# A change to a kernel

A Trainium2 kernel in raw Bass. Each change is traced through the code before it is run; then its result is given, and at the end why.

## The inputs

From the reference program:

~~~python
kernel_name = 'mk_seq_postln_d2_jaxref_r4_341c7e'
~~~

The reference program's inputs, by name, type and shape:

~~~text
L0_attn_x: float32 [4, 512, 512]
L0_attn_qk_w: float32 [512, 512]
L0_attn_vg_w: float32 [1024, 512]
L0_attn_o_w: float32 [512, 512]
L0_attn_a_w: float32 [16, 512]
L0_attn_b_w: float32 [16, 512]
L0_attn_b_bias: float32 [16]
L0_attn_beta_bias: float32 [16]
L0_attn_A_log: float32 [16]
L0_attn_dt_bias: float32 [16]
L0_attn_q_conv_w: float32 [256, 1, 4]
L0_attn_k_conv_w: float32 [256, 1, 4]
L0_attn_v_conv_w: float32 [512, 1, 4]
L0_ffn_gate_weight: float32 [8, 512]
L0_ffn_gate_up_weights: float32 [8, 704, 512]
L0_ffn_down_weights: float32 [8, 512, 352]
L0_ffn_shared_gate_up: float32 [1408, 512]
L0_ffn_shared_down: float32 [512, 704]
L1_attn_in_proj_w: float32 [2048, 512]
L1_attn_conv_w: float32 [1024, 4]
L1_attn_conv_b: float32 [1024]
L1_attn_x_proj_w: float32 [160, 1024]
L1_attn_dt_proj_w: float32 [1024, 128]
L1_attn_dt_proj_b: float32 [1024]
L1_attn_A_log: float32 [1024, 16]
L1_attn_D: float32 [1024]
L1_attn_out_proj_w: float32 [512, 1024]
L1_ffn_W_up: float32 [2048, 512]
L1_ffn_W_gate: float32 [2048, 512]
L1_ffn_W_down: float32 [512, 2048]
~~~

## The kernel

This version passes the check below. Parts that the changes do not touch are left out, as marked.

~~~python
from contextlib import ExitStack
import numpy as np
import concourse.bass as bass
from concourse import mybir
F32 = mybir.dt.float32
F32R = mybir.dt.float32r
BF16 = mybir.dt.bfloat16
U32 = mybir.dt.uint32
ALU = mybir.AluOpType
ACT = mybir.ActivationFunctionType
AX_X = mybir.AxisListType.X
ds = bass.ds
P = 128
B, T, D = 4, 512, 512
KT = D // P
NTOK = B * T
H, DK, DV = 16, 16, 32
# ... lines 18 to 22 left out
NQKV = 8
# ... lines 24 to 26 left out
GUW = 2 * D + P
# ... lines 28 to 34 left out
WALL = WGU + 3 * D
DI, NS, DTR = 1024, 16, 128
NDT = DI // P
# ... lines 38 to 41 left out
EPS_RMS = float(np.finfo(np.float32).eps)
# ... lines 43 to 46 left out
    def link(self, ins):
        self.n += 1
        ins.then_inc(self.sem, 1)
        self.eng.wait_ge(self.sem, self.base + self.n)
def build(nc, a, out):
    ctx = ExitStack()
    with ctx:
        def sb(name, shape, dt=F32):
            return ctx.enter_context(nc.sbuf_tensor(name, shape, dt))
# ... lines 56 to 68 left out
        guh = [rview(at, 2 * D) for at in (37888, 38912, 33024, 34048)]
        gul = [rview(at, 2 * D) for at in (39936, 40960, 35072, 36096)]
        dnh = [rview(at, D) for at in (41984, 42496, 37120, 37632)]
        dnl = [rview(at, D) for at in (43008, 43520, 38144, 42496)]
# ... lines 73 to 88 left out
        ar = sb("arena", [P, 47104])
# ... lines 90 to 104 left out
        vtok = view(28672 + 6144, 2048, "p (t c) -> p t c", t=KT)
        EX = 36864
        acc = view(EX, 1024, "p (s t) -> p s t", s=2)
        qks = view(EX + 1024, 2048, "p (c t) -> p c t", c=4)
        sq = view(EX + 3072, 2048, "p (c t) -> p c t", c=4)
        gst = view(EX + 5120, 2048, "p (c t) -> p c t", c=4)
        vst = view(EX + 7168, 2048, "p (c t) -> p c t", c=4)
        rows = view(EX + 9216, 1024, "p (s t) -> p s t", s=2)
        PM = view(EX + 6144, 4096, "p (j l i) -> p j l i", j=CH, l=2 * TL)
        PT = view(12288, 4096, "p (j l i) -> p j l i", j=CH, l=2 * TL)
        ptmp = view(16384, 3600)
        KQX = view(EX, 4096, "p (s l w m) -> p s l w m", s=2, l=TL, w=2)
        KX, QX = KQX[:, :, :, 0], KQX[:, :, :, 1]
        TX = view(EX + 4096, 2048, "p (s l m) -> p s l m", s=2, l=TL)
        AX_ = view(EX + 6144, 2048, "p (s l m) -> p s l m", s=2, l=TL)
        KDX = view(EX + 8192, 2048, "p (s l m) -> p s l m", s=2, l=TL)
        tmpA = sb("tmpA", [P, 4, 512])
        dec = sb("dec", [P, 4, TL * NCH])
        bcol, nbg, gC, dcol = (dec[:, i].rearrange("p (l c) -> p l c", l=TL) for i in range(4))
        tA = tmpA[:].rearrange("p a t -> p (a t)")
        S = tA[:, 0:512].rearrange("p (s l v) -> p s l v", s=2, l=TL)
        R = tA[:, 512:1024].rearrange("p (s l v) -> p s l v", s=2, l=TL)
        Vn = tA[:, 1024:1536].rearrange("p (s l v) -> p s l v", s=2, l=TL)
        kst = tA[:, 1536:1792].rearrange("p (g m) -> p g m", g=HG)
        small = sb("small", [P, 64])
        cst = sb("cst", [P, a["cst"].shape[1]])
        c0 = [0]
        def const(n):
            c0[0] += n
            return cst[:, c0[0] - n:c0[0]]
        ident = const(P)
        selk = const(2 * 32).rearrange("p (c h) -> p c h", c=2)
        selkT = const(2 * P).rearrange("p (c m) -> p c m", c=2)
        bones = const(P)
        delta = const(T)
        smask = const(T)
        bmask = const(8)
        dl16 = const(CH * CH).rearrange("p (j i) -> p j i", j=CH)
# ... lines 143 to 149 stand in the diff
        malog = const(NDT * NS).rearrange("p (c n) -> p c n", c=NDT)
        epsc = sb("epsc", [P, 4])
        onesd = sb("onesd", [P, P])
        r_ix = sb("r_ix", [P, 4, 8], U32)
        dtb2 = sb("dtb2", [P, NDT])
# ... lines 155 to 161 stand in the diff
        w_exp = scratch("w_exp", (E, P, WGU))
        x_scr = scratch("x_scr", (NBLK * BLK, D))
        o_scr = scratch("o_scr", (NBLK * BLK, D))
        o_fm = scratch("o_fm", (B, H * DV, T))
        m_scr = scratch("m_scr", (P, TL * T))
        t_scr = scratch("t_scr", (P, TL * T))
        names = """consts xload wload conv_mm first_ok conv_ok qs_ok g_mm g_free g_out vt_out ab_mm gt_mm gt_a gt_d
        gt_row sq_ok nrm_mm std_ok rinv_ok bc_mm bc_used ab_used dch ach pch ini kx_ok g1_mm g_ev m_out
        m_in t_out t_in v_in pt_ok kx2_ok qx_ok tx_ok ax_ok kt_mm kdx_ok ks_mm r_ok tr_mm vn_ok st_mm
        s_ok o_mm o_ok osq_ok ostd_ok og_ok ms_mm kst_ok kst_mm xl_in on2 orv y_mm x_ok zr_out rl_out mk_ok sc_out gt_in0 gt_in1 ln_mean ln_c
        ln_c2 ln_sq ln_var ln_std ln_done out_done dvx lg_mm rt_d rt_a f_du f_g f_u
        f_s f_act xw_in cw_used c_mm c_first c_ok c_sil xp_mm xd_ok bc_out dt_mm dt_ok
        sp_a sp_d sp_f du_ok out_mm res_ok da_ok db_ok sc hc_ok red_mm ys_ok y_ok z_mm z_ok f_gh f_gs
        f_dh f_ds f_hh f_hl xh_ok xl_ok tw_in th_ok tl_ok ab_ok sum_mm sc_ok tq_ok t_g t_u t_s
        t_up t_act t_dn ach2 dch2 dch3""".split()
        names += [f"f_gin{i}" for i in range(4)] + [f"f_din{i}" for i in range(4)] + ["cw_in0", "cw_in1"] + [f"bc_in{q}" for q in range(2)]
        names += [f"o_out{b}" for b in range(B)] + ["ol_in0", "ol_in1"]
        s = {n: sem(n) for n in names}
        base = {}
        def renew(new, old, at):
            s[new], base[new] = s[old], at
        def wait(eng, name, n):
            eng.wait_ge(s[name], base[name] + n)
        for new, old, at in (
                ("xt_mm", "conv_mm", NQKV * B), ("xt_ok", "first_ok", NQKV * B), ("rk_mm", "gt_mm", B), ("sl_ok", "gt_row", B),
                ("rk_ini", "sq_ok", B), ("sh_mm", "nrm_mm", B), ("sx_ok", "std_ok", B), ("wh_ok", "rinv_ok", B),
                ("wl_ok", "bc_mm", 4 * B), ("bx_mm", "g_mm", 8 * B), ("bxh_ok", "ab_mm", 2 * B), ("bxl_ok", "gt_a", 2 * B),
                ("bg_mm", "gt_d", 2 * B), ("bu_mm", "qs_ok", NQKV * B), ("bs_ok", "kx_ok", NCH), ("ba_ok", "kx2_ok", NCH),
                ("bt_mm", "qx_ok", NCH), ("bah_ok", "tx_ok", NCH), ("bal_ok", "ax_ok", NCH), ("bd_mm", "ks_mm", NCH),
                ("bo_ok", "r_ok", 2 + NCH), ("cm_a", "tr_mm", NCH), ("cm_ok", "vn_ok", NCH), ("pad_ok", "st_mm", NCH), ("ct_mm", "kst_ok", NCH),
                ("cx_ok", "kst_mm", NCH),
                ("w_in0", "m_in", 256), ("w_in1", "t_out", 128), ("xr_in0", "xload", 64),
                ("xr_in1", "wload", 48), ("oo_out0", "g_out", 64), ("oo_out1", "vt_out", 64)):
            renew(new, old, at)
        lnsq = tmpA[:]
        lnstd = dec[:, 0:2].rearrange("p a t -> p (a t)")
        lnrs = dec[:, 2:4].rearrange("p a t -> p (a t)")
        ot = view(37888, 4096, "p (s k t) -> p s k t", s=2, k=KT)
# ... lines 200 to 203 left out
        gu = [view(at, 2 * D) for at in (25856, 26880, 27904, 28928, 29952, 30976)]
        dn = [view(at, D) for at in (29952, 30464, 30976, 31488, 32000, 32512)]
# ... lines 206 to 233 left out
        eid_i = sb("eid_i", [P, NBLK], U32)
# ... lines 235 to 246 left out
        spe = tmpA[:].rearrange("p c t -> p (c t)")
# ... lines 248 to 279 left out
        def root_act(act, q):
            act.wait_ge(s["ln_var"], q + 1)
            nc.scalar.activation(lnstd, psum[:, 7], ACT.Sqrt, bias=epsc[:, 1:2]).then_inc(s["ln_std"], 1)
# ... lines 283 to 285 left out
        def center_dve(dve, q):
            v = nc.vector
            xb = x[:, :, (q % B) * T:(q % B + 1) * T]
            dve.wait_ge(s["ln_mean"], q + 1)
            v.tensor_tensor(xb, xb, psum[:, 7].unsqueeze(1).broadcast_to([P, KT, T]), ALU.subtract).then_inc(s["ln_c"], 1)
# ... lines 291 to 296 left out
        def apply_scale_dve(dve, q):
            xb = x[:, :, (q % B) * T:(q % B + 1) * T]
            dve.wait_ge(s["ln_c2"], q + 1)
            nc.vector.tensor_tensor(xb, xb, lnrs.unsqueeze(1).broadcast_to([P, KT, T]), ALU.mult).then_inc(s["ln_done"], 1)
# ... lines 301 to 303 left out
        def mean_pe(pe, q):
            mm = nc.tensor.matmul
            pe.wait_ge(s["x_ok"], q + 1)
            xb = x[:, :, (q % B) * T:(q % B + 1) * T]
            for k in range(KT):
                ins = mm(psum[:, 7], onesd[:], xb[:, k], start=(k == 0), stop=(k == KT - 1))
# ... lines 310 to 317 left out
        def prepare_sync(sp, part):
            if part < 3:
                for k in range(8 * part, min(8 * part + 8, NBLK)):
                    sp.dma_start(x_scr[BLK * k:BLK * k + BLK].rearrange("(p r) c -> p r c", p=P),
                                 LT[:, 3].unsqueeze(1).broadcast_to([P, 2, D])).then_inc(s["zr_out"], 16)
            for e in range(2 * part, 2 * part + 2):
                f = FE * e
                while f < FE * (e + 1):
                    n = min(P - f % P, FE * (e + 1) - f)
                    to = w_exp[e].rearrange("p (q f) -> p q f", f=FE)[:, :, f - FE * e:f - FE * e + n]
                    at = a["gu0"][f // P][:, 0:2 * D].rearrange("p (q m) -> p q m", m=P)[:, :, f % P:f % P + n]
# ... lines 329 to 332 left out
        def moe_sync(sp):
            def shared(n):
# ... lines 335 to 337 left out
                elif n >= back:
                    sp.wait_ge(s["f_gs"], n - back + 1)
                sp.dma_start(gu[slot(n)], a["gu0"][EC + i][:, 0:2 * D]).then_inc(s[f"f_gin{u}"], 16)
# ... lines 341 to 343 left out
            def weights(k):
# ... lines 345 to 349 left out
                sp.dma_start(wraw[u][:, WGU:WGU + 2 * D].rearrange("p (j d) -> p j d", j=2),
                             dn_exp[ds(e, 1), 0:2 * P].rearrange("o (j p) d -> p (o j) d", p=P)).then_inc(s[f"w_in{u}"], 16)
                sp.dma_start(wraw[u][0:FT, WGU + 2 * D:WALL],
# ... lines 353 to 385 left out
        UN = 4 * NS
# ... lines 387 to 399 left out
        def scan_sync(sp):
# ... lines 401 to 412 left out
            def fill_bc(k):
                if k >= RING:
                    sp.wait_ge(s["hc_ok"], k - RING + 1)
                rows = bc_scr[k // UN].rearrange("(w n) t -> n w t", w=2)[unit(k % UN)[1]]
                sp.dma_start(BC[:, k % RING], rows.partition_broadcast(P)).then_inc(bc_in[k % RING][0], 16)
# ... lines 418 to 455 left out
        def moe_pool(pool):
# ... lines 457 to 459 left out
            for t in range(NT):
                wait(pool, "xt_ok", t + 1)
                for i in range(2):
                    at = bass.IndirectOffsetOnAxis(ap=slot_i[:, i * NT + t:i * NT + t + 1], axis=0)
# ... lines 464 to 466 left out
            def fetch(b):
                for t in range(4):
                    for i in range(2):
                        c = i * NT + 4 * b + t
                        at = bass.IndirectOffsetOnAxis(ap=slot_i[:, c:c + 1], axis=0)
# ... lines 472 to 510 left out
        def route_exp(act, b):
            act.wait_ge(s["rt_d"], b + 1)
            nc.scalar.activation(r_e, r_e, ACT.Exp).then_inc(s["rt_a"], 1)
        def moe_act(act):
            cp = nc.scalar.copy
            def silu(n):
# ... lines 517 to 519 left out
                nc.scalar.activation(hs[pair(n)], psum[:, 4], ACT.Silu).then_inc(s["f_s"], 1)
# ... lines 521 to 549 left out
            def silu_b(h):
# ... lines 551 to 553 left out
                nc.scalar.activation(hsil[:, h % 2], psum[:, G_BANK[h % 2], 0:FE], ACT.Silu).then_inc(s["bs_ok"], 1)
# ... lines 555 to 565 left out
            def scale_rows(i):
# ... lines 567 to 570 left out
                for w, o in ((0, ytk[:, t]), (1, G[b][:, t, 1])):
                    nc.scalar.activation(o, G[b][:, t, w], ACT.Identity, scale=wtop[:, w, i:i + 1]).then_inc(s["cm_a"], 1)
# ... lines 573 to 616 left out
        def scan_act(act):
            act.sem_inc(s["dt_ok"], 2)
            ch = Chain(act, s["ach2"])
            ch.link(nc.scalar.activation(negA2[:], malog.rearrange("p c n -> p (c n)"), ACT.Exp))
            ch.link(nc.scalar.mul(negA2[:], negA2[:], -1.0))
            ch.link(nc.scalar.mul(dtb2[:], mamc[:, :, 5], 2.0))
            def first_tap(b, c):
# ... lines 624 to 628 left out
                nc.scalar.activation(cacc[:, c % 2], psum[:, 4 + c % 2], ACT.Identity, scale=mamc[:, c, 3:4],
                                     bias=mamc[:, c, 4:5]).then_inc(s["c_first"], 1)
            def silu(b, c):
# ... lines 632 to 634 left out
                nc.scalar.activation(xs[:, b % 2, c], cacc[:, c % 2], ACT.Silu).then_inc(s["c_sil"], 1)
# ... lines 636 to 643 left out
            def dt_in(b, c0):
                for c in (c0, c0 + 1):
# ... lines 646 to 648 left out
                    nc.scalar.activation(dt[:, b % 2, c], psum[:, 4 + c % 2], ACT.Identity, bias=dtb2[:, c:c + 1]).then_inc(s["dt_ok"], 1)
            def exp_half(b, h):
# ... lines 651 to 653 left out
                ch.link(nc.scalar.activation(spe, dt[:, b % 2, 4 * h:4 * h + 4].rearrange("p c t -> p (c t)"), ACT.Abs))
                nc.scalar.activation(spe, spe, ACT.Exp, scale=-1.0).then_inc(s["sp_a"], 1)
            def log_half(b, h):
                act.wait_ge(s["sp_d"], 2 * b + h + 1)
                nc.scalar.activation(spu, spu, ACT.Ln).then_inc(s["sp_a"], 1)
            def decays(b, i):
# ... lines 660 to 662 left out
                for t in range(2):
# ... lines 664 to 666 left out
                    nc.scalar.activation(psum[:, 2 + t], dt[:, b % 2, j + t], ACT.Exp, scale=negA2[:, at:at + 1]).then_inc(s["da_ok"], 1)
# ... lines 668 to 733 left out
        def ternary_act(act):
# ... lines 735 to 737 left out
            for w in range(3):
                for h in range(4):
                    m = tgu[h][:, :, w] if w < 2 else tdn[h // 2][:, 4 * (h % 2):4 * (h % 2) + 4]
                    nc.scalar.activation(tg, m, ACT.Abs, accum_out=tsc[:, 4 * w + h:4 * w + h + 1]).then_inc(s["ab_ok"], 1)
# ... lines 742 to 744 left out
            def evac(n, u):
                act.wait_ge(s["t_act"], n + 1)
                act.wait_ge(s["t_g"], n + 1)
                nc.scalar.activation(ts[:, u % 2], psum[:, 4], ACT.Silu, scale=tsc[:, 15:16]).then_inc(s["t_s"], 1)
                act.wait_ge(s["t_u"], n + 1)
                nc.scalar.activation(tu[:, u % 2], psum[:, 5], ACT.Identity, scale=tsc[:, 16:17]).then_inc(s["t_up"], 1)
# ... lines 751 to 787 left out
        def slots_dve(dve, ch):
# ... lines 789 to 796 left out
            ch.link(v.tensor_scalar(tot_e, of_tile, float(D), None, ALU.mult))
# ... lines 798 to 820 left out
        def residual_only(dve, q):
            xb = x[:, :, (q % B) * T:(q % B + 1) * T]
            dve.wait_ge(s["y_mm"], q + 1)
            nc.vector.tensor_tensor(xb, xb, psum[:, 0:4], ALU.add).then_inc(s["x_ok"], 1)
        def moe_dve(dve, ch):
# ... lines 826 to 856 left out
            def add_shared(b):
                xb = x[:, :, b * T:(b + 1) * T]
# ... lines 859 to 861 left out
                v.tensor_tensor(xb, xb, psum[:, 0:4], ALU.add).then_inc(s["sx_ok" if b < B - 1 else "x_ok"], 1)
# ... lines 863 to 948 left out
        def residual_dve(dve, q):
            xb = x[:, :, (q % B) * T:(q % B + 1) * T]
            dve.wait_ge(s["y_mm"], q + 1)
            nc.vector.tensor_tensor(xb, xb, psum[:, 0:4], ALU.add).then_inc(s["x_ok"], 1)
            dve.wait_ge(s["x_ok"], q + 1)
            ln_dve(dve, q)
        def scan_dve(dve):
# ... lines 956 to 959 left out
            def conv(b, c):
                dve.wait_ge(s["c_first"], NDT * b + c + 1)
                o, ps = cacc[:, c % 2], psum[:, 4 + c % 2]
                for j in (1, 2, 3):
                    ins = v.scalar_tensor_tensor(out=o[:, j:], in0=ps[:, 0:T - j], scalar=mamc[:, c, 3 - j:4 - j],
# ... lines 965 to 996 left out
            def gate(b, c):
                xc, yc = xs[:, b % 2, c], dt[:, b % 2, c]
                dve.wait_ge(s["ys_ok"], NDT * b + c + 1)
                v.scalar_tensor_tensor(out=yc, in0=xc, scalar=mamd[:, c:c + 1], in1=yc, op0=ALU.mult,
# ... lines 1001 to 1004 left out
            def residual_tile(b, m):
                xb = x[:, m, b * T:(b + 1) * T]
# ... lines 1007 to 1010 left out
                v.tensor_tensor(xb, xb, psum[:, OUT_BANK[m]], ALU.add).then_inc(s["res_ok" if m < 3 else "x_ok"], 1)
# ... lines 1012 to 1060 left out
        def ternary_dve(dve):
# ... lines 1062 to 1066 left out
            ch.link(v.tensor_scalar(mean, mean, D / (F1 * D), EPS_T, ALU.mult, ALU.add))
# ... lines 1068 to 1092 left out
            def residual(b):
                q = 3 * B + b
                xb = x[:, :, b * T:(b + 1) * T]
                dve.wait_ge(s["y_mm"], q + 1)
                v.scalar_tensor_tensor(out=xb, in0=psum[:, 0:4], scalar=tsc[:, 17:18], in1=xb, op0=ALU.mult,
# ... lines 1098 to 1138 left out
        piece = ((P, 0, WGU // 2), (P, WGU // 2, WGU), (P, WGU, WGU + 2 * D), (FT, WGU + 2 * D, WALL))
        def moe_pe(pe):
# ... lines 1141 to 1177 left out
            def tile_in(t):
# ... lines 1179 to 1185 left out
                for k in range(KT):
                    ins = tr(psum[:, 7, k * P:(k + 1) * P], x[:, k, t * P:(t + 1) * P], ident)
# ... lines 1188 to 1195 left out
            def tokens_t(h):
# ... lines 1197 to 1203 left out
                for k in range(KT):
                    ins = tr(psum[:, 6, k * P:(k + 1) * P], xr[:, u, r, k * P:(k + 1) * P], ident)
                ins.then_inc(s["bx_mm"], 1)
            def gate_or_up_b(h, w):
# ... lines 1208 to 1214 left out
                elif h == 1:
# ... lines 1216 to 1226 left out
            def act_t(h):
# ... lines 1228 to 1233 left out
                for j in range(3):
                    ins = tr(psum[:, 7, j * P:(j + 1) * P], hact[:, h % 2, j * P:(j + 1) * P], ident)
                ins.then_inc(s["bt_mm"], 1)
            def down_b(h):
# ... lines 1238 to 1244 left out
                for j in range(3):
                    p, c, m = (P, P, FT)[j], WGU + D * j, slice(j * P, (j + 1) * P)
                    o, wh, wl = psum[:, 2 + h % 2], whi[u][0:p, c:c + D], wlo[u][0:p, c:c + D]
# ... lines 1248 to 1251 left out
            def combine_t(i):
# ... lines 1253 to 1258 left out
                for k in range(KT):
                    ins = tr(psum[:, 6, k * P:(k + 1) * P], ytk[:, t, k * P:(k + 1) * P], ident)
# ... lines 1261 to 1302 left out
        def scan_pe(pe):
            mm = nc.tensor.matmul
            pe.wait_ge(s["xw_in"], 32)
            def proj(kind, b, c, bank, done):
                n = slot_of(kind, b) + c // 2
                pe.wait_ge(s[f"cw_in{n % 2}"], 16 * (n // 2 + 1))
                for k in range(KT):
                    at = ((c % 2) * KT + k) * P
                    ins = mm(psum[:, bank], cw[:, n % 2, at:at + P], x[:, k, b * T:(b + 1) * T], start=(k == 0), stop=(k == KT - 1))
                ins.then_inc(s[done], 1)
                if c % 2:
                    pe.wait_ge(s[done], NDT * b + c + 1)
                    pe.sem_inc(s["cw_used"], 1)
            def x_tile(b, c):
# ... lines 1317 to 1325 left out
                proj("x", b, c, 4 + c % 2, "c_mm")
# ... lines 1327 to 1352 left out
            def sums(b, i):
# ... lines 1354 to 1357 left out
                for t in range(2):
                    ins = mm(psum[:, t], ident, dB[:, k % 4, t], start=(n == 0), stop=(n == NS - 1))
                ins.then_inc(s["red_mm"], 1)
            def z_tile(b, c):
# ... lines 1362 to 1365 left out
                proj("z", b, c, 4 + c % 2, "z_mm")
# ... lines 1367 to 1474 left out
        def _(sp):
# ... lines 1476 to 1481 left out
            for b in range(B):
                prepare_sync(sp, b)
                sp.wait_ge(s["g_free"], 2 + 8 * b + 4)
                sp.dma_start(g_scr[b], gst.rearrange("p c t -> p (c t)")).then_inc(s["g_out"], 16)
                sp.wait_ge(s["g_free"], 2 + 8 * b + 8)
                sp.dma_start(v_tok[b].rearrange("(t p) c -> p t c", p=P), vtok).then_inc(s["vt_out"], 16)
            sp.wait_ge(s["vt_out"], 16 * B)
            for hg in range(HG):
                for h in range(8):
                    c = (hg * 8 + h) * DV
                    sp.dma_start(V16[16 * h:16 * h + 16, hg],
# ... lines 1493 to 1517 left out
        def _(pool):
# ... lines 1519 to 1522 left out
            nc.gpsimd.memset(onesd[:], 1.0 / D).then_inc(s["ini"], 1)
            nc.gpsimd.memset(LT[:, 3], 0.0).then_inc(s["ini"], 1)
            pool.wait_ge(s["consts"], 16)
            pool.wait_ge(s["bc_used"], 4 + 4 * B)
            pool.wait_ge(s["qs_ok"], NQKV * B)
            pool.wait_ge(s["g_out"], 16 * B)
            pool.wait_ge(s["vt_out"], 16 * B)
            def expand(dst, src, i, done):
                nc.gpsimd.tensor_tensor(dst.rearrange("p l (h j) -> p l h j", h=8),
                                        src[:, :, ds(i * CH, CH)].unsqueeze(2).broadcast_to([P, TL, 8, CH]),
                                        bmask.unsqueeze(1).unsqueeze(3).broadcast_to([P, TL, 8, CH]),
                                        ALU.mult).then_inc(done, 1)
            with pool.Fori(0, NCH // 2) as half:
                for u in range(2):
                    c = 2 * half
                    pool.wait_ge(s["g1_mm"], c + u + 1)
                    expand(KX[:, u], KQ[:, 0], c + u, s["kx_ok"])
            pool.wait_ge(s["g1_mm"], 2 + NCH)
            with pool.Fori(0, NCH // 2) as half:
                for u in range(2):
                    c = 2 * half
                    pool.wait_ge(s["kt_mm"], c + u + 1)
                    pool.wait_ge(s["r_ok"], c + u + 2)
                    expand(KX[:, u], KQ[:, 0], c + u, s["kx2_ok"])
                    pool.wait_ge(s["o_mm"], c + u + 1)
                    expand(QX[:, u], QT, c + u, s["qx_ok"])
            for b in range(B):
                u = b % 2
                pool.wait_ge(s[f"ol_in{u}"], 32 * (b // 2 + 1))
                if b == 1:
                    route_consts_pool(pool)
                nc.gpsimd.tensor_tensor(gl[:, u], gl[:, u], ot[:, u], ALU.mult).then_inc(s["og_ok"], 1)
            moe_pool(pool)
            scan_pool(pool)
            ternary_pool(pool)
        @block.scalar
        def _(act):
            ch = Chain(act, s["ach"])
            act.wait_ge(s["ini"], 4)
            act.sem_inc(s["o_ok"], 2)
            act.wait_ge(s["consts"], 16)
# ... lines 1564 to 1571 stand in the diff
                    if c < NQKV:
# ... lines 1573 to 1592 stand in the diff
                        act.wait_ge(s["conv_ok"], 2 + NQKV * b + c)
                        dst = qks[:, c - 1] if c <= 4 else vst[:, c - 5]
                        nc.scalar.activation(dst, acc[:, (c - 1) % 2], ACT.Silu).then_inc(s["qs_ok"], 1)
# ... lines 1596 to 1618 stand in the diff
                    act.wait_ge(s["ks_mm"], c + u + 1)
                    nc.scalar.copy(kst, psum[:, u, 0:HG * P].rearrange("p (g m) -> p g m", g=HG)).then_inc(s["kst_ok"], 1)
                    act.wait_ge(s["tr_mm"], c + u + 1)
                    nc.scalar.copy(Vn[:, u], psum[:, 6, 256:512].rearrange("p (l v) -> p l v", l=TL)).then_inc(s["vn_ok"], 1)
            def o_square(b):
                act.wait_ge(s[f"ol_in{b % 2}"], 32 * (b // 2 + 1))
                if b:
                    act.wait_ge(s["ms_mm"], 4 * b)
                nc.scalar.activation(osq, ot[:, b % 2], ACT.Square).then_inc(s["osq_ok"], 1)
            def o_root(b):
                if b:
                    act.wait_ge(s["on2"], 4 * b)
                for j in range(4):
                    act.wait_ge(s["ms_mm"], 4 * b + j + 1)
                    nc.scalar.activation(ostd[:, j], psum[:, 4 + j % 2], ACT.Sqrt, bias=epsc[:, 2:3]).then_inc(s["ostd_ok"], 1)
            o_square(0)
            o_root(0)
            for b in range(B):
                if b + 1 < B:
                    o_square(b + 1)
                    o_root(b + 1)
                if b:
                    route_exp(act, b - 1)
                square_act(act, b)
                root_act(act, b)
            route_exp(act, B - 1)
            moe_act(act)
            scan_act(act)
            ternary_act(act)
        @block.vector
        def _(dve):
            ch = Chain(dve, s["dch"])
            v = nc.vector
            gt = [gst[0:H, i] for i in range(4)]
            dve.wait_ge(s["consts"], 16)
            dve.sem_inc(s["conv_ok"], 2)
            dve.sem_inc(s["tl_ok"], 2)
            dve.sem_inc(s["bc_used"], 4)
            dve.sem_inc(s["ab_used"], 2)
            dve.sem_inc(s["g_ev"], 2)
            dve.sem_inc(s["kdx_ok"], 1)
            dve.sem_inc(s["r_ok"], 2)
            for b in range(B):
# ... lines 1662 to 1686 stand in the diff
                    dve.wait_ge(s["bc_mm"], 4 * b + i + 1)
                    dst = KQ[:, 1 - i // 2, (i % 2) * B + b]
                    v.scalar_tensor_tensor(out=dst, in0=qks[:, i], scalar=SCALE if i < 2 else 1.0,
                                           in1=psum[:, (i + 1) % 2], op0=ALU.mult, op1=ALU.mult).then_inc(s["bc_used"], 1)
                dve.wait_ge(s["bc_used"], 4 + 4 * (b + 1))
                if b == 3:
                    dve.wait_ge(s["zr_out"], 16 * NBLK)
                for hg in range(HG):
                    l = hg * B + b
                    dve.wait_ge(s["ab_mm"], 2 * b + hg + 1)
                    pa, pb = psum[:, 2], psum[:, 3]
                    a0, a1, gm, t3 = (tmpA[:, i] for i in range(4))
                    ch.link(v.tensor_tensor(a0, pa, smask, ALU.mult))
                    ch.link(v.tensor_tensor(a1, pa, a0, ALU.subtract))
                    ch.link(v.tensor_tensor_scan(LT[:, l], a0, delta, 0.0, ALU.mult, ALU.add))
                    ch.link(v.tensor_tensor_scan(gm, a0, a1, 0.0, ALU.mult, ALU.add))
                    ch.link(v.tensor_tensor(QT[:, l], KQ[:, 1, l], gm, ALU.mult))
                    ch.link(v.tensor_tensor(t3, gm, delta, ALU.mult))
                    c3 = "p (c i) -> p c i"
                    ch.link(v.tensor_reduce(nbg[:, l], t3.rearrange(c3, i=CH), AX_X, ALU.add))
                    ch.link(v.tensor_tensor(t3, pb, delta, ALU.mult))
                    ch.link(v.tensor_reduce(bcol[:, l], t3.rearrange(c3, i=CH), AX_X, ALU.add))
                    ch.link(v.scalar_tensor_tensor(out=nbg[:, l], in0=nbg[:, l], scalar=-1.0, in1=bcol[:, l],
                                                   op0=ALU.mult, op1=ALU.mult))
                    ch.link(v.tensor_tensor(LTB[:, l], LT[:, l], delta, ALU.subtract))
                    ch.link(v.tensor_copy(gC[:, l], gm.rearrange(c3, i=CH)[:, :, CH - 1]))
                    ch.link(v.tensor_copy(dcol[:, l], LT[:, l].rearrange(c3, i=CH)[:, :, CH - 1]))
                    v.tensor_tensor(LTB[:, l], LTB[:, l], pb, ALU.mult).then_inc(s["ab_used"], 1)
            dve.wait_ge(s["ab_used"], 2 + 2 * B)
            with dve.Fori(0, NCH // 2) as half:
                for u in range(2):
                    c = 2 * half
                    dve.wait_ge(s["g1_mm"], 2 + c + u + 1)
                    g = psum[:, u, 0:256].rearrange("p (l i) -> p l i", l=TL)
                    v.tensor_tensor(MT[:, :, ds((c + u) * CH, CH)], g[:, :, 0:CH], LTB[:, :, ds((c + u) * CH, CH)], ALU.mult)
                    v.tensor_tensor(AT[:, :, ds((c + u) * CH, CH)], g[:, :, CH:2 * CH], LT[:, :, ds((c + u) * CH, CH)],
                                    ALU.mult).then_inc(s["g_ev"], 1)
            dve.wait_ge(s["v_in"], 256)
            ch.link(v.tensor_tensor(V, V, bcol.unsqueeze(3).broadcast_to([P, TL, NCH, DV]), ALU.mult))
            dve.wait_ge(s["g_out"], 16 * B)
# ... lines 1727 to 1771 left out
                    dve.wait_ge(s["orv"], 4 * b + j + 1)
                    v.tensor_tensor(ot[:, b % 2, j], ostd[:, j], gl[:, b % 2, j], ALU.mult).then_inc(s["on2"], 1)
            gated(0)
            for b in range(B):
                if b + 1 < B:
                    gated(b + 1)
                if b == 0:
                    dve.wait_ge(s["xl_in"], 32)
                residual_only(dve, b)
                if b:
                    route_dve(dve, b - 1, ch)
                center_dve(dve, b)
                scale_dve(dve, b)
            route_dve(dve, B - 1, ch)
            moe_dve(dve, ch)
            scan_dve(dve)
            ternary_dve(dve)
        @block.tensor
        def _(pe):
            mm = nc.tensor.matmul
            pe.wait_ge(s["consts"], 16)
            pe.wait_ge(s["wload"], 48)
            pe.sem_inc(s["g1_mm"], 2)
            pe.sem_inc(s["o_mm"], 2)
            pe.sem_inc(s["kt_mm"], 2)
            pe.sem_inc(s["cw_used"], 2)
            pe.sem_inc(s["red_mm"], 4)
            pe.sem_inc(s["t_dn"], 4)
            for b in range(B):
                pe.wait_ge(s["xload"], 64)
                xb = xin[:, :, b * T:(b + 1) * T]
                def proj(c, bank, done):
                    for k in range(KT):
                        ins = mm(psum[:, bank], wproj[:, c, k], xb[:, k], start=(k == 0), stop=(k == KT - 1))
                    ins.then_inc(done, 1)
                def spread(hg):
                    if hg == 0:
                        pe.wait_ge(s["gt_row"], b + 1)
# ... lines 1810 to 1849 stand in the diff
                    mm(psum[:, bank], pace_l, pace_r, start=True, stop=True)
            pe.wait_ge(s["ab_used"], 2 + 2 * B)
            pace(2, 16)
            with pe.Fori(0, NCH // 2) as half:
                for u in range(2):
                    c = 2 * half
                    pe.wait_ge(s["kx_ok"], c + u + 1)
                    pe.wait_ge(s["g_ev"], c + u + 1)
                    for l in range(TL):
                        if l in (2, 4, 6):
                            pace(2, 1)
                        ins = mm(psum[:, u, l * 32:(l + 1) * 32], KX[:, u, l], KQ[:, :, l, ds((c + u) * CH, CH)], start=True, stop=True)
                    ins.then_inc(s["g1_mm"], 1)
            with pe.Fori(0, NCH // 2) as half:
                for u in range(2):
                    c = 2 * half
                    i = c + u
                    pe.wait_ge(s["kx2_ok"], i + 1)
                    pe.wait_ge(s["s_ok"], i + 1)
                    for l in range(TL):
                        q = DV * (l % B)
                        ins = mm(psum[q:q + DV, u, l // B * P:(l // B + 1) * P], S[:, u, l], KX[:, u, l], start=True, stop=True)
                    ins.then_inc(s["ks_mm"], 1)
                    def keys_t(ls):
                        for l in ls:
                            ins = nc.tensor.transpose(psum[:, 4 + l // 4, (l % 4) * P:(l % 4 + 1) * P], KX[:, u, l], ident)
                        return ins
                    pe.wait_ge(s["kdx_ok"], i + 1)
                    keys_t(range(4))
                    pe.wait_ge(s["kst_ok"], i + 1)
                    for g in range(HG):
                        ins = nc.tensor.transpose(psum[:, 6, g * P:(g + 1) * P], kst[:, g], ident)
                    ins.then_inc(s["kst_mm"], 1)
                    keys_t(range(4, TL)).then_inc(s["kt_mm"], 1)
                    pace(u, 1)
                    pe.wait_ge(s["r_ok"], 2 + i + 1)
                    pe.wait_ge(s["tx_ok"], i + 1)
                    for l in range(TL):
# ... lines 1888 to 1924 left out
                if b:
                    logits_pe(pe, b - 1)
                mean_pe(pe, b)
                pace(0, 11)
                var_pe(pe, b)
            logits_pe(pe, B - 1)
            moe_pe(pe)
            scan_pe(pe)
            ternary_pe(pe)
def kernel(**inp):
    import concourse.bacc as bacc
    from concourse.bass_utils import run_bass_kernel_spmd as run
    g = {k: np.asarray(v) for k, v in inp.items()}
    f = np.float32
    def tiles(w):
        r, c = w.shape
        return np.ascontiguousarray(w.reshape(r // P, P, c // P, P).transpose(3, 0, 2, 1))
    def lhs(w):
        return np.ascontiguousarray(w.T.reshape(w.shape[1] // P, P, w.shape[0]).transpose(1, 0, 2))
    def flat(v):
        return v.reshape(P, -1)
    p = np.arange(P)
    tok = np.arange(T)
    selk = np.zeros((P, 2, 32), f)
    selkT = np.zeros((P, 2, P), f)
    for c in range(2):
        for h in range(8):
            selk[16 * h:16 * h + 16, c, 8 * c + h] = 1
            for r in (0, 32):
                selkT[r + 8 * c + h, c, 16 * h:16 * h + 16] = 1
    delta = (p[:, None] % CH == tok[None] % CH).astype(f)
    bones = (p[:, None] // DV == p[None] // DV).astype(f) * f(1 / DV)
    smask = np.broadcast_to((tok % CH != 0).astype(f), (P, T))
    bmask = (p[:, None] // CH == np.arange(8)[None]).astype(f)
    dl16 = np.broadcast_to(np.eye(CH, dtype=f).reshape(1, -1), (P, CH * CH))
    iota8 = np.broadcast_to(np.arange(E, dtype=f), (P, E))
    conv = np.concatenate([g["L0_attn_q_conv_w"], g["L0_attn_k_conv_w"], g["L0_attn_v_conv_w"]])[:, 0]
    convw = conv.reshape(NQKV, P, 4).transpose(1, 0, 2)
# ... lines 1963 to 1975 stand in the diff
        "wproj": tiles(np.concatenate([g["L0_attn_qk_w"], g["L0_attn_vg_w"]])),
        "wo": lhs(g["L0_attn_o_w"]),
    }
    gu_w = g["L0_ffn_gate_up_weights"]
    sh = g["L0_ffn_shared_gate_up"]
    fs = sh.shape[0] // 2
    rows_all = NC0 * P
    gate = np.zeros((rows_all, D), f)
    up = np.zeros((rows_all, D), f)
    down = np.zeros((rows_all, D), f)
    gate[:E * FE] = gu_w[:, :FE].reshape(E * FE, D)
    up[:E * FE] = gu_w[:, FE:].reshape(E * FE, D)
    down[:E * FE] = g["L0_ffn_down_weights"].transpose(0, 2, 1).reshape(E * FE, D)
    gate[E * FE:E * FE + fs] = sh[:fs]
    up[E * FE:E * FE + fs] = sh[fs:]
    down[E * FE:E * FE + fs] = g["L0_ffn_shared_down"].T
    def gate_up(gt, upw, n):
        t = np.stack([gt.reshape(n, P, KT, P), upw.reshape(n, P, KT, P)])
        return t.transpose(1, 4, 3, 0, 2)
    gu0 = np.zeros((NC0, P, GUW), f)
    gu0[:, :, :2 * D] = gate_up(gate, up, NC0).reshape(NC0, P, 2 * D)
    own = np.minimum(np.arange(rows_all) // FE, E).reshape(NC0, P)
    for e in range(E + 1):
        gu0[:, e, 2 * D:] = own == e
    wu, wg, wd = g["L1_ffn_W_up"], g["L1_ffn_W_gate"], g["L1_ffn_W_down"]
    gu1 = np.stack([wu.reshape(NC1, P, KT, P), wg.reshape(NC1, P, KT, P)]).transpose(4, 1, 0, 3, 2).reshape(P, -1)
    dn1 = np.ascontiguousarray(wd.T).reshape(NC1, P, D).transpose(1, 0, 2).reshape(P, -1)
    arrays.update({
        "gu0": gu0,
        "dn0": down.reshape(NC0, P, D),
        "inw": tiles(g["L1_attn_in_proj_w"]).reshape(P, 8, 1024),
        "outw": lhs(g["L1_attn_out_proj_w"]).reshape(P, NDT, KT, P).transpose(0, 2, 1, 3).reshape(P, KT, 1024),
        "xpw": lhs(g["L1_attn_x_proj_w"]),
        "dtw": lhs(g["L1_attn_dt_proj_w"]).reshape(P, DI),
        "gu1": gu1,
        "dn1": dn1,
    })
    nc = bacc.Bacc("TRN2", target_bir_lowering=False, num_devices=1)
    arrays = {n: np.ascontiguousarray(v) for n, v in arrays.items()}
# ... lines 2015 to 2020 left out
    return np.ascontiguousarray(y.transpose(2, 1, 0)).reshape(B, T, D)
~~~

## The check

Each version is built for the chip and then run in the instruction-level simulator with its race detector on. The run must end, and the outputs must be finite and agree with the reference within bounds. A version can fail by a data race, a semaphore race, a deadlock, NaN or inf, wrong values, a read of memory that it has not written, or a refusal by the build. The simulator fills memory that was never written with NaN and refuses most reads of bytes that still belong to an earlier tile.

## Change 1, to the kernel above

~~~diff
--- before.py
+++ after.py
@@ -143,7 +143,7 @@
         iota8 = const(8)
         convw = const(NQKV * 4).rearrange("p (c j) -> p c j", c=NQKV)
         hp = const(4)
-        wab = const(KT * 32).rearrange("p (k m) -> p k m", k=KT)
+        wab = const(KT * 48).rearrange("p (k m) -> p k m", k=KT)
         gw = const(KT * E).rearrange("p (k e) -> p k e", k=KT)
         mamc = const(NDT * 6).rearrange("p (c j) -> p c j", c=NDT)
         mamd = const(NDT)
@@ -155,7 +155,7 @@
         negA2 = sb("negA2", [P, NDT * NS])
         tsc = sb("tsc", [P, 24])
         negA = sb("negA", [H, 1])
-        bb = sb("bb", [H, 1])
+        bb = sb("bb", [48, 1])
         psum = ctx.enter_context(nc.psum_tensor("psum", [P, 8, 512], F32))
         g_scr = scratch("g_scr", (B, P, 4 * T))
         v_tok = scratch("v_tok", (B, T, H * DV))
@@ -1564,8 +1564,7 @@
             act.sem_inc(s["g_free"], 2)
             ch.link(nc.scalar.activation(small[0:H, 0:1], hp[0:H, 3:4], ACT.Exp))
             ch.link(nc.scalar.mul(negA[:], small[0:H, 0:1], -1.0))
-            ch.link(nc.scalar.activation(bb[:], hp[0:H, 1:2], ACT.Identity, bias=hp[0:H, 2:3]))
-            rw = rows[0:H]
+            ch.link(nc.scalar.activation(bb[32:48], hp[32:48, 1:2], ACT.Identity, bias=hp[32:48, 2:3]))
             gt = [gst[0:H, i] for i in range(4)]
             for b in range(B):
                 for c in range(NQKV + 1):
@@ -1573,20 +1572,8 @@
                         act.wait_ge(s["conv_mm"], NQKV * b + c + 1)
                         if c >= 2 or b:
                             act.wait_ge(s["qs_ok"], NQKV * b + c - 1)
-                        nc.scalar.activation(acc[:, c % 2], psum[:, 6 + c % 2], ACT.Identity,
+                        nc.scalar.activation(acc[:, c % 2], psum[:, 4 + c % 4], ACT.Identity,
                                              scale=convw[:, c, 3:4]).then_inc(s["first_ok"], 1)
-                    if c == 2:
-                        act.wait_ge(s["gt_mm"], b + 1)
-                        if b:
-                            act.wait_ge(s["g_out"], 16 * b)
-                            act.wait_ge(s["ab_mm"], 2 * b)
-                        ch.link(nc.scalar.activation(rw[:, 1], psum[0:H, 3], ACT.Sigmoid, bias=bb[:]))
-                        ch.link(nc.scalar.activation(gt[0], psum[0:H, 2], ACT.Identity, bias=hp[0:H, 0:1]))
-                        ch.link(nc.scalar.activation(gt[1], gt[0], ACT.Abs))
-                        nc.scalar.activation(gt[1], gt[1], ACT.Exp, scale=-1.0).then_inc(s["gt_a"], 1)
-                    if c == 3:
-                        act.wait_ge(s["gt_d"], 2 * b + 1)
-                        nc.scalar.activation(gt[3], gt[2], ACT.Ln).then_inc(s["gt_a"], 1)
                     if c:
                         if c == 1 and b:
                             act.wait_ge(s["bc_used"], 4 + 4 * b)
@@ -1596,23 +1583,35 @@
                     if c == 4:
                         act.wait_ge(s["qs_ok"], NQKV * b + 4)
                         nc.scalar.activation(sq, qks, ACT.Square).then_inc(s["sq_ok"], 1)
+                        act.wait_ge(s["gt_mm"], b + 1)
+                        if b:
+                            act.wait_ge(s["g_out"], 16 * b)
+                            act.wait_ge(s["ab_mm"], 2 * b)
+                        ch.link(nc.scalar.activation(rows[32:48, 1], psum[32:48, 2], ACT.Sigmoid, bias=bb[32:48]))
+                        ch.link(nc.scalar.activation(gt[0], psum[0:H, 2], ACT.Identity, bias=hp[0:H, 0:1]))
+                        ch.link(nc.scalar.activation(gt[1], gt[0], ACT.Abs))
+                        nc.scalar.activation(gt[1], gt[1], ACT.Exp, scale=-1.0).then_inc(s["gt_a"], 1)
                     if c == 5:
-                        act.wait_ge(s["gt_d"], 2 * b + 2)
-                        nc.scalar.activation(rw[:, 0], gt[0], ACT.Exp, scale=negA[:]).then_inc(s["gt_row"], 1)
+                        act.wait_ge(s["gt_d"], 2 * b + 1)
+                        nc.scalar.activation(gt[3], gt[2], ACT.Ln).then_inc(s["gt_a"], 1)
                     if c == 6:
                         act.wait_ge(s["nrm_mm"], b + 1)
                         if b:
                             act.wait_ge(s["ab_used"], 2 + 2 * b)
                         nc.scalar.activation(tmpA[0:64, 3], psum[0:64, 0], ACT.Sqrt, bias=epsc[0:64, 0:1]).then_inc(s["std_ok"], 1)
+                    if c == 7:
+                        act.wait_ge(s["gt_d"], 2 * b + 2)
+                        nc.scalar.activation(rows[0:H, 0], gt[0], ACT.Exp, scale=negA[:]).then_inc(s["gt_row"], 1)
+                act.wait_ge(s["gt_row"], b + 1)
                 for i in range(4):
                     act.wait_ge(s["g_mm"], 8 * b + i + 1)
-                    nc.scalar.activation(gst[:, i], psum[:, 4 + i % 2], ACT.Silu).then_inc(s["g_free"], 1)
+                    nc.scalar.activation(gst[:, i], psum[:, 4 + i], ACT.Silu).then_inc(s["g_free"], 1)
                 if b:
                     act.wait_ge(s["vt_out"], 16 * b)
                 for i in range(4):
                     act.wait_ge(s["g_mm"], 8 * b + 4 + i + 1)
                     nc.scalar.copy(vtok[:, :, i * P:(i + 1) * P],
-                                   psum[:, 4 + i % 2].rearrange("p (t c) -> p t c", t=4)).then_inc(s["g_free"], 1)
+                                   psum[:, 4 + i].rearrange("p (t c) -> p t c", t=4)).then_inc(s["g_free"], 1)
             with act.Fori(0, NCH // 2) as half:
                 for u in range(2):
                     c = 2 * half
@@ -1662,25 +1661,25 @@
                 for c in range(NQKV):
                     dve.wait_ge(s["first_ok"], NQKV * b + c + 1)
                     o = acc[:, c % 2]
-                    ps = psum[:, 6 + c % 2]
+                    ps = psum[:, 4 + c % 4]
                     for j in (1, 2, 3):
                         ins = v.scalar_tensor_tensor(out=o[:, j:], in0=ps[:, 0:T - j], scalar=convw[:, c, 3 - j:4 - j],
                                                      in1=o[:, j:], op0=ALU.mult, op1=ALU.add)
                         if j < 3:
                             ch.link(ins)
                     ins.then_inc(s["conv_ok"], 1)
-                    if c == 1:
+                    if c == 5:
                         dve.wait_ge(s["gt_a"], 2 * b + 1)
                         v.tensor_scalar(gt[2], gt[1], 1.0, None, ALU.add).then_inc(s["gt_d"], 1)
                         dve.wait_ge(s["gt_d"], 2 * b + 1)
                         ch.link(v.scalar_tensor_tensor(out=gt[1], in0=gt[2], scalar=-1.0, in1=gt[1], op0=ALU.add, op1=ALU.subtract))
-                    if c == 2:
+                        ch.link(v.tensor_scalar(rows[32:48, 1], rows[32:48, 1], 2.0, None, ALU.mult))
+                    if c == 6:
                         dve.wait_ge(s["gt_a"], 2 * b + 2)
                         ch.link(v.tensor_tensor(gt[3], gt[3], gt[1], ALU.subtract))
                         v.scalar_tensor_tensor(out=gt[0], in0=gt[0], scalar=0.0, in1=gt[3], op0=ALU.max,
                                                op1=ALU.add).then_inc(s["gt_d"], 1)
-                        ch.link(v.tensor_scalar(rows[0:H, 1], rows[0:H, 1], 2.0, None, ALU.mult))
-                    if c == 5:
+                    if c == 7:
                         dve.wait_ge(s["std_ok"], b + 1)
                         v.reciprocal(tmpA[0:64, 2], tmpA[0:64, 3]).then_inc(s["rinv_ok"], 1)
                 for i in range(4):
@@ -1810,40 +1809,55 @@
                     else:
                         pe.wait_ge(s["ab_used"], 2 + 2 * b + 1)
                     mm(psum[:, 2], selkT[0:H, hg], rows[0:H, 0], start=True, stop=True)
-                    mm(psum[:, 3], selkT[0:H, hg], rows[0:H, 1], start=True, stop=True).then_inc(s["ab_mm"], 1)
+                    mm(psum[:, 3], selkT[32:48, hg], rows[32:48, 1], start=True, stop=True).then_inc(s["ab_mm"], 1)
+                def ring_wait(j):
+                    if j >= 12:
+                        pe.wait_ge(s["g_free"], 2 + 8 * b + j - 12 + 1)
+                    elif j >= 4:
+                        pe.wait_ge(s["conv_ok"], 2 + NQKV * b + j - 4 + 1)
+                    elif b:
+                        pe.wait_ge(s["g_free"], 2 + 8 * b - 4 + j + 1)
+                def gate_tile(i):
+                    ring_wait(NQKV + i)
+                    proj(NQKV + i, 4 + i, s["g_mm"])
+                def values_t(i):
+                    ring_wait(NQKV + 4 + i)
+                    pe.wait_ge(s["qs_ok"], NQKV * b + 4 + i + 1)
+                    for t in range(KT):
+                        ins = nc.tensor.transpose(psum[:, 4 + i, t * P:(t + 1) * P], vst[:, i, t * P:(t + 1) * P], ident)
+                    ins.then_inc(s["g_mm"], 1)
+                def inverse_norms(i):
+                    if i >= 2:
+                        pe.wait_ge(s["bc_used"], 4 + 4 * b + i - 1)
+                    r = 32 * (i // 2)
+                    mm(psum[:, (i + 1) % 2], selkT[r:r + 32, i % 2], tmpA[r:r + 32, 2], start=True, stop=True).then_inc(s["bc_mm"], 1)
                 for c in range(NQKV):
-                    pe.wait_ge(s["conv_ok"], NQKV * b + c + 1)
-                    proj(c, 6 + c % 2, s["conv_mm"])
-                    if c == 1:
+                    ring_wait(c)
+                    proj(c, 4 + c % 4, s["conv_mm"])
+                    if c == 3:
                         pe.wait_ge(s["ab_used"], 2 + 2 * b)
-                        for w in range(2):
-                            for k in range(KT):
-                                ins = mm(psum[0:H, 2 + w], wab[:, k, w * H:(w + 1) * H], xb[:, k], start=(k == 0), stop=(k == KT - 1))
+                        for k in range(KT):
+                            ins = mm(psum[0:48, 2], wab[:, k], xb[:, k], start=(k == 0), stop=(k == KT - 1))
                         ins.then_inc(s["gt_mm"], 1)
-                    if c == 5:
+                    if c == 6:
                         pe.wait_ge(s["sq_ok"], b + 1)
                         pe.wait_ge(s["bc_used"], 4 + 4 * b)
                         for i in range(4):
                             ins = mm(psum[32 * (i // 2):32 * (i // 2) + 32, 0], selk[:, i % 2], sq[:, i], start=(i % 2 == 0), stop=(i % 2 == 1))
                         ins.then_inc(s["nrm_mm"], 1)
+                gate_tile(0)
+                gate_tile(1)
                 pe.wait_ge(s["rinv_ok"], b + 1)
+                inverse_norms(0)
+                inverse_norms(1)
+                gate_tile(2)
+                inverse_norms(2)
+                inverse_norms(3)
+                spread(0)
+                gate_tile(3)
                 for i in range(4):
-                    if i >= 2:
-                        pe.wait_ge(s["bc_used"], 4 + 4 * b + i - 1)
-                    r = 32 * (i // 2)
-                    mm(psum[:, (i + 1) % 2], selkT[r:r + 32, i % 2], tmpA[r:r + 32, 2], start=True, stop=True).then_inc(s["bc_mm"], 1)
-                spread(0)
-                for i in range(4):
-                    pe.wait_ge(s["g_free"], 8 * b + i + 1)
-                    proj(NQKV + i, 4 + i % 2, s["g_mm"])
-                    if i == 2:
-                        spread(1)
-                for i in range(4):
-                    pe.wait_ge(s["g_free"], 8 * b + 4 + i + 1)
-                    pe.wait_ge(s["qs_ok"], NQKV * b + 4 + i + 1)
-                    for t in range(KT):
-                        ins = nc.tensor.transpose(psum[:, 4 + i % 2, t * P:(t + 1) * P], vst[:, i, t * P:(t + 1) * P], ident)
-                    ins.then_inc(s["g_mm"], 1)
+                    values_t(i)
+                spread(1)
             pace_l, pace_r = ident.bitcast(BF16)[:, 0:P], delta.bitcast(BF16)[:, 0:T]
             def pace(bank, n):
                 for _ in range(n):
@@ -1963,13 +1977,14 @@
     hp = np.zeros((P, 4), f)
     for i, n in enumerate(("L0_attn_dt_bias", "L0_attn_b_bias", "L0_attn_beta_bias", "L0_attn_A_log")):
         hp[:H, i] = g[n]
+        hp[32:32 + H, i] = g[n]
     mamc = np.concatenate([g["L1_attn_conv_w"], g["L1_attn_conv_b"][:, None], g["L1_attn_dt_proj_b"][:, None]],
                           axis=1).reshape(NDT, P, 6).transpose(1, 0, 2)
     mamd = g["L1_attn_D"].reshape(NDT, P).T
     malog = g["L1_attn_A_log"].reshape(NDT, P, NS).transpose(1, 0, 2)
     cst = np.concatenate([flat(np.ascontiguousarray(v)) for v in (
         np.eye(P, dtype=f), selk, selkT, bones, delta, smask, bmask, dl16, iota8, convw, hp,
-        lhs(np.concatenate([g["L0_attn_a_w"], g["L0_attn_b_w"]])), lhs(g["L0_ffn_gate_weight"]), mamc, mamd, malog)], axis=1)
+        lhs(np.concatenate([g["L0_attn_a_w"], np.zeros((16, D), f), g["L0_attn_b_w"]])), lhs(g["L0_ffn_gate_weight"]), mamc, mamd, malog)], axis=1)
     arrays = {
         "cst": cst,
         "x": lhs(g["L0_attn_x"].reshape(NTOK, D)),
~~~

### Trace

1. Hunks in order.
   - `wab` grows from `KT * 32` to `KT * 48` columns of `cst`; later constants shift by 64.
   - `bb` becomes `[48, 1]`.
   - Scalar: beta bias and sigmoid move to partitions 32:48; first taps read bank `4 + c % 4`; the gate chain moves to c = 4, 5, 7; a `gt_row` wait is added; the g and v evacuations read bank `4 + i`.
   - Vector: the same conv banks; gate steps move to c = 5, 6; the reciprocal moves to c = 7.
   - Tensor: `ring_wait`, one merged 48-row gate matmul into bank 2, helpers, and a new order for gate tiles, norms and spreads.
   - Host: `hp` rows 32:48 and 16 zero rows between `a_w` and `b_w`.

2. Constants. The host concatenates 16 + 16 + 16 = 48 rows, and `lhs` gives (128, 4, 48), so 192 columns match `const(KT * 48)`. `cst` takes its width from the array, so `gw`, `mamc` and later slices stay aligned. `wab[:, k]` has 48 columns: output row m < 16 is a, rows 32..47 are b. Rows 16..31 come out zero and are not read. `hp[32:32 + H, i] = g[n]` supplies rows 32:48 before `bb[32:48]` reads them, and only `bb[32:48]` is read in printed lines.

3. Space. Printed SBUF tensors: arena 188416, tmpA 8192, dec 4096 (TL 8, NCH 32), small 256, cst 2316 x 4 = 9264, epsc 16, onesd 512, r_ix 128, dtb2 32, negA2 512, tsc 96, negA 4, bb 4, and eid_i at most 96 (`prepare_sync` covers 24 blocks). The sum is 211624 against about 212992 usable. Growth is 256 bytes; `bb` stays 4 per partition. About 1.3 KiB remains, but allocations in omitted lines cannot be counted. No printed line shows an overflow; some risk remains.

4. Operand legality. Does `mm(psum[:, 3], selkT[32:48, hg], rows[32:48, 1])` fit? Both operands start at partition 32 with K = 16, a valid row position by the Trainium skill's TensorE page. The host fills `selkT` for `r in (0, 32)` at `r + 8 * c + h`, so rows 32..47 hold the same selector as 0..15. Row tiles 0 and 32 must not write one bank and quadrant together: this pair writes banks 2 and 3. The inverse norms at r = 0 and r = 32 share banks, but i = 2 waits `bc_used` 4+4b+1 and i = 3 waits 4+4b+2, so the earlier writes were consumed first. The 32:48 activation and vector operands have matching partitions.

5. The ring. Positions are j = 0..7 conv, 8..11 gates, 12..15 values, on bank 4 + j % 4.
   - j = 4, b = 0: waits `conv_ok` 3, which is preset 2 plus conv 0. Conv 0 waited `first_ok`, so Scalar's read of bank 4 is done also.
   - j = 8: waits 2+5, conv 4, the last user of bank 4. j = 11 waits conv 7 on bank 7.
   - j = 12: waits `g_free` 2+8b+1, gate evacuation 0. j = 15 waits 2+8b+4.
   - b = 1, j = 0: waits `g_free` 2+8-4+1 = 7, the fifth evacuation of batch 0, values 0, bank 4. j = 3 waits 10, the last.
   Each wait names exactly the bank's last reader, with preset 2 counted.

6. Gate projection. It writes `psum[0:48, 2]` after `ab_used` 2+2b, so Vector's `pa` reads are over. Scalar waits `gt_mm` b+1 and reads 32:48 and 0:16. `spread(0)` overwrites bank 2 only after `gt_row` b+1; the linked reads precede that increment. The old bank 3 gate read is gone. K accumulation runs with start at k = 0 over one region, so has_written bits are clean.

7. Is the doubling ordered? Sigmoid is linked before `gt_a` 2b+1; Vector waits that, then doubles rows[32:48, 1] through `ch.link` at c = 5. `gt_d` 2b+2 comes later at c = 6, then Scalar's Exp raises `gt_row`, then the matmul reads. The order closes without depending on `rinv_ok`. For the next batch, Sigmoid waits `ab_mm` 2b, covering both rows reads.

8. gst overlay. `gt` lives in `gst[0:H]`. Its writing waits `g_out` 16b. With Exp moved to c = 7, might the Silu of gate 0 overwrite `gt[0]` early? `act.wait_ge(s["gt_row"], b + 1)` stands before that loop, and `gt_d` 2b+2 covers Vector's uses. Closed.

9. Progress, batch 0. Scalar c = 4: tap 4, silu 3, Square, wait `gt_mm` 1; Tensor issues that after proj 3, before waiting for conv 0. Scalar c = 5: tap 5, silu 4, then `gt_d` 1; Vector raises it after conv 5, which needs only tap 5. Ln gives `gt_a` 2. Scalar c = 6: tap 6 and silu 5, then `nrm_mm` 1; Tensor supplies it after proj 6, needing conv 2 and `sq_ok`. Vector c = 6 gives `gt_d` 2. Scalar c = 7 takes tap 7, silu 6, Exp, `gt_row`. Vector c = 7 waits `std_ok`, raised at Scalar c = 6. No cycle appears.

10. Tail. Gates 0 and 1 need conv 4 and 5. `rinv_ok` follows conv 7. Inverse norms 2 and 3 wait on Vector's first two `bc_used`, whose inputs are inverse norms 0 and 1. `spread(0)` needs `gt_row`, which precedes Scalar's `g_mm` waits. Gate 3 follows. Values 0..3 need gate evacuations and `qs_ok` up to 8b+8, raised at c = 8. `spread(1)` waits `ab_used` 2+2b+1 from Vector's hg = 0 after `ab_mm` 2b+1. Vector enters the next conv loop only after hg = 1; Tensor has issued it by then.

11. Middle batch b = 2. `g_out` 32 and `vt_out` 32 come from the sync queue, whose `g_free` waits 2+8+4 and 2+8+8 are met by batch 1. The gate matmul waits `ab_used` 6, met after both scans of batch 1. At b = 3, `zr_out` depends on the sync queue's parts 0..2, queued before batch 3's `g_free` waits. Visible dependencies there do not need batch 3; lines 329 to 332 are omitted.

12. Leaving the phase. Values now also occupy banks 6 and 7, formerly conv only. Could later transposes into bank 6 overtake Scalar's copy? The Pool waits `vt_out` 16*B, which follows `g_free` 2+8B, before raising `kx_ok`; Tensor waits `kx_ok` in the first chunk loop, before the second loop's transposes into bank 6. `pace(2, 16)` touches only bank 2 after `ab_used` 2+2B. Closed.

13. Other reuse. vst[0] is rewritten in the next batch after Scalar waited all `g_mm` of the current one. tmpA slot 2 is overwritten by the scan after `bc_used` 4+4(b+1), hence after all `bc_mm`. Totals for `gt_a`, `gt_d`, `gt_mm`, `g_mm`, `ab_mm`, `gt_row` stay 2B, 2B, B, 8B, 2B, B, so the `renew` bases hold.

14. Weighing. No fault is found in printed lines. The riskiest new access is the four-bank ring, closed by `ring_wait` and, at phase exit, by `vt_out` feeding `kx_ok`. The remaining doubts are SBUF space in omitted allocations and unseen lines. The forecast is a pass.

Verdict before the run: it passes the check (chance of passing: 88 in 100).

### Result

The version passed the check.

## Why change 1 passed

A near version failed with a data race:

~~~text
RaceCondition: Single-core race (core 0)
WRITE(arena) without proper synchronization with prior op READ(arena) which is Activation instruction #26, but this WRITE is only synchronized with Activation instructions through #24.
Prior Instruction I-3048 : ACT Activation wait:S[gt_d]>=2 out=[dt.float32@arena_set+46080:[[47104, 16], [1, 512]]] in=[dt.float32@arena_set+41984:[[47104, 16], [1, 512]], 0, dt.float32@negA_set:[[1, 16], [1, 1]], 0] func=ActivationFunctionType.Exp  update:S[gt_row]++1
[cut]
~~~

From that version to this one:

~~~diff
--- before.py
+++ after.py
@@ -1603,4 +1603,5 @@
                         act.wait_ge(s["gt_d"], 2 * b + 2)
                         nc.scalar.activation(rows[0:H, 0], gt[0], ACT.Exp, scale=negA[:]).then_inc(s["gt_row"], 1)
+                act.wait_ge(s["gt_row"], b + 1)
                 for i in range(4):
                     act.wait_ge(s["g_mm"], 8 * b + i + 1)
~~~

The weak place is the overlay of `gt[0]` on `gst[0:H, 0]`. The Exp for `rows[0:H, 0]` reads it, and the Silu of gate tile 0 rewrites `gst[:, 0]`.

In the old kernel `spread(0)` waited `gt_row` before Tensor issued the gate projections, so Scalar's `g_mm` wait already implied that the Exp had finished. Now `gate_tile(0)` and `gate_tile(1)` are issued before `spread(0)`. The chain for `gate_tile(0)` needs `conv_ok`, `sq_ok` and similar counts, not `gt_row`, so `g_mm` no longer covers the Exp. The line `act.wait_ge(s["gt_row"], b + 1)` restores that order directly.

The near version differs only by lacking that line. Its message names the prior reader: I-3048, Exp, waiting `gt_d` >= 2, reading arena offset 41984 and updating `gt_row`. 36864 + 5120 = 41984 is `gst`, tile 0. The writer is cut from the message; it is likely the Silu into `gst[:, 0]`, covered only through Activation #24 while the read is #26.

The deciding rule follows from the message and the repair together: a write needs a synchronised path from the earlier read, and following it in Scalar's program does not count, since the added wait stands on Scalar itself. Whether the chip would let this later write overtake the read is not run.

The trace in hindsight. The forecast was right. Step 8 decided it: it asked whether the Silu of gate 0 could overwrite `gt[0]` and closed on the exact line whose absence fails. It did not say that moving `gate_tile(0)` ahead of `spread(0)`, together with moving the Exp to c = 7, is what makes the line necessary. The pass settles the doubt of step 3, SBUF space in allocations left out, and that of step 11, the omitted lines of `prepare_sync`, as far as build and simulator go. Step 14 ranked the four-bank ring as riskiest; the near run shows that the `gst` overlay also hung on a single line.

To carry over. When matmuls are moved ahead of a step that waited on a semaphore, check each consumer of their completion count for buffer reuse that this wait used to protect, same-engine reads followed by writes included.
